# Two graph attention layers over gathered neighbour lists, with dense fallback

A Trainium2 kernel in Tile, and a series of changes to it. Each change is traced through the code, then its result is given.

The fast path ranks nodes by degree, lists each node's neighbours in `SLOTS[t]` padded slots, and gathers neighbour rows by indirect DMA into a ring of `RING + MORE` = 19 slots; indices of padded slots are out of bounds, so their rows are skipped. For each tile of 128 nodes the Vector engine forms logits and a softmax with its maximum, the Scalar engine takes the softmax's exponentials and builds scaled diagonals or scales rows, and the Tensor engine sums weighted rows in PSUM before projection, residual and layer norm. Three ring tiles, `held`, serve as setup and layer-0 scratch and join the ring for layer 1. Coroutines and timed events fix the program order of four engines, and tracked dependencies insert the semaphores. `checks` writes `flag` for graphs whose lists do not fit, for which a dense general path exists.

## The inputs

The reference program's inputs, by name, type and shape:

~~~text
x: float32 [8, 2048, 256]
adj: int32 [2048, 2048]
L0_gnn_W1: float32 [256, 256]
L0_gnn_W2: float32 [256, 256]
L0_gnn_W3: float32 [256, 256]
L1_gnn_W: float32 [256, 256]
L1_gnn_a: float32 [128]
~~~

## The kernel

This version passes the check below. Parts that the changes do not touch are left out, as marked.

~~~python
import math
from collections import deque
from contextlib import ExitStack
from functools import partial
from heapq import heappop, heappush
import concourse.bass as bass
import concourse.tile as tile
from concourse import mybir
from concourse.bass import ts
from concourse.masks import make_identity
from concourse._compat import with_exitstack
F32 = mybir.dt.float32
BF16 = mybir.dt.bfloat16
I32 = mybir.dt.int32
I16 = mybir.dt.int16
I8 = mybir.dt.int8
AF = mybir.ActivationFunctionType
ALU = mybir.AluOpType
AX = mybir.AxisListType
PSUM = bass.MemoryType.PSUM
AT = bass.IndirectOffsetOnAxis
P = 128
ALPHA = 0.2
EPS = 1e-5
H = 4
D = 64
MASKED = -127.0
DOWN = 2.0**-60
UP = 2.0**60
LOWEST = -3.0e38
SLOTS = (36, 23, 22, 20, 20, 19, 18, 17, 17, 16, 16, 15, 14, 14, 13, 11)
MAIN = 26
EXTRA = SLOTS[0] - MAIN
CHUNK = 2
RING = 16
MORE = 3
SPLIT = 16
LATE = 6
SLACK = (9, 4)
AHEAD = 2
SHARE = 5
FAR = float(2**16)
class Weights:
    def __init__(self, nc, const, tmp, ps_tile, w1, w2, w3, wq, a, C, tag, homes=None):
        KC = C // P
        self.ident = const.tile([P, P], F32, tag="ident", name=f"{tag}ident")
        make_identity(nc, self.ident)
        self.mhalf = const.tile([P, 1], F32, tag="mhalf", name=f"{tag}mhalf")
        nc.gpsimd.memset(self.mhalf, -0.5)
        self.roots = const.tile([P, 2], F32, tag="roots", name=f"{tag}roots")
        nc.gpsimd.memset(self.roots[:, 0:1], EPS)
        nc.gpsimd.memset(self.roots[:, 1:2], -math.log(2.0) / 3.0)
        if homes is None:
            homes = [const.tile([P, KC, C], F32, tag=n, name=f"{tag}{n}_sb") for n in ("A", "w3")]
        self.A, self.w3 = homes
        self.sqs = const.tile([P, KC, C + 3 * H], F32, tag="wqs", name=f"{tag}wqs")
        self.wqs = self.sqs[:, :, H:]
        a_bc = const.tile([P, 2 * D], F32, tag="a_bc", name=f"{tag}a_bc")
        w12 = tmp.tile([P, 2, KC, C], F32, tag="t", name=f"{tag}w12")
# ... lines 60 to 65 left out
    def products(self):
        nc, tmp, ps_tile, C, tag = self.of
        w12, a_bc = self.given
        KC = C // P
        wT = tmp.tile([P, 2, KC, C], F32, tag="t", name=f"{tag}wT")
# ... lines 71 to 90 left out
        for k in range(KC):
            for j in range(2):
                prod = tmp.tile([P, H, D], F32, tag="t", name=f"{tag}wa_{k}_{j}")
# ... lines 94 to 103 left out
    def rows_of(self, nc, const, j, C):
        self.wd = const.tile([P, C // P, P], F32, tag="wd", name="wd")
        nc.gpsimd.memset(self.wd, 0.0)
        for k in range(C // P):
            nc.vector.tensor_copy(
                self.wd[:, k, :].rearrange("p (h r) -> p h r", h=H)[:, :, 0],
                self.wqs[:, k, C + (1 - j) * H : C + (2 - j) * H],
            )
# ... lines 112 to 124 left out
):
    nc = tc.nc
    B, N, C = x.shape
    NT = N // P
    KC = C // P
    HB = B // 2
    HC = HB * C
    MOST = 2 + MAIN // 2 + EXTRA
    HG = HB * H
    HW = HC // 2
    CD = C + H
    QW = 2 * CD
    offs = [sum(SLOTS[:t]) for t in range(NT)]
    total = sum(SLOTS)
    const = ctx.enter_context(tc.tile_pool(name="const", bufs=1))
    ring = ctx.enter_context(tc.tile_pool(name="ring", bufs=RING + MORE))
    xrp = ctx.enter_context(tc.tile_pool(name="xres", bufs=4))
    wp = ctx.enter_context(tc.tile_pool(name="wide", bufs=4))
    ep = ctx.enter_context(tc.tile_pool(name="e", bufs=3))
    dp = ctx.enter_context(tc.tile_pool(name="diag", bufs=4))
    sp = ctx.enter_context(tc.tile_pool(name="small", bufs=4))
    ps = ctx.enter_context(tc.tile_pool(name="ps", bufs=4, space=PSUM))
    psa = ctx.enter_context(tc.tile_pool(name="psa", bufs=4, space=PSUM))
    def ps_tile(name):
        return ps.tile([P, 512], F32, tag="ps", name=name)
    def acc_tile(name):
        return psa.tile([P, 512], F32, tag="acc", name=name)
    def ring_tile(name):
        return ring.tile([P, CHUNK * 2 * QW], F32, tag="ring", name=name)
    def wide_tile(name):
        return wp.tile([P, 2 * QW], F32, tag="t", name=name)
    def gather(dst, table, index):
        nc.gpsimd.indirect_dma_start(
            out=dst, out_offset=None, in_=table, in_offset=AT(ap=index, axis=0),
            bounds_check=table.shape[0] - 1, oob_is_err=False,
        )
    def scatter(group, table, index, src):
        nc.gpsimd.engine_nop()
        ins = nc.gpsimd.indirect_dma_start(
            out=table, out_offset=AT(ap=index, axis=0), in_=src, in_offset=None
        )
        tc.declare_no_dep(ins.ins, group=group, reason="no row is written twice")
        tc.add_to_no_dep_group(group, ins.ins)
    xg = [tc.dram_tile([N, HC], F32, name=f"xg_{h}") for h in range(2)]
    edges = tc.dram_tile([N, N], I16, name="edges")
    x1s = [tc.dram_tile([N, HC], F32, name=f"x1s_{h}") for h in range(2)]
    qg = [tc.dram_tile([N, 2 * QW], F32, name=f"qg_{h}") for h in range(2)]
    own_d = [tc.dram_tile([N, HG], F32, name=f"own_{h}") for h in range(2)]
    nc.scalar.preload_act_table_set("natural_log_exp_and_others")
    setup = tc.manual_schedule()
    setup.__enter__()
    held = [ring_tile(f"held_{i}") for i in range(MORE)]
    kept = held[2][:, : 2 * KC * C].rearrange("p (i k c) -> p i k c", i=2, k=KC)
    q_rows = held[2][:, 2 * KC * C :][:, : 2 * (QW + 2 * H)].rearrange("p (r w) -> p r w", r=2)
    w = Weights(nc, const, wp, ps_tile, w1, w2, w3, wq, a, C, "", (kept[:, 0], kept[:, 1]))
    ident = w.ident
    g_rows = held[0][:, : 2 * HC].rearrange("p (i c) -> p i c", i=2)
    xo_rows, hs_rows = held[1][:, :HC], held[1][:, HC : 2 * HC]
    for r in held[:2]:
        nc.gpsimd.memset(r[:, 2 * HC :], 0.0)
    twice = const.tile([P, 64], F32, tag="twice", name="twice")
    nc.vector.tensor_tensor(twice, ident[:, :64], ident[:, 64:], ALU.add)
    adjs = []
    for it in range(NT):
        r = ring_tile(f"adj_{it}")
        nc.sync.dma_start(r[:, :N].bitcast(I32), adj[ts(it, P), :])
        adjs.append(r)
    count = xrp.tile([P, N], I16, tag="xr", name="count")
    nc.gpsimd.iota(count, pattern=[[1, N]], base=1, channel_multiplier=0)
    ids = const.tile([P, NT], F32, tag="ids", name="ids")
    nc.gpsimd.iota(
        ids, pattern=[[P, NT]], base=0, channel_multiplier=1, allow_small_or_imprecise_dtypes=True
    )
    one = const.tile([P, 1], F32, tag="one", name="one")
    nc.gpsimd.memset(one, 1.0)
    ones = const.tile([P, P], F32, tag="ones", name="ones")
    nc.gpsimd.memset(ones, 1.0)
    deg = const.tile([P, NT], F32, tag="deg", name="deg")
    junk = hs_rows.bitcast(BF16)[:, :N]
    def numbered(r):
        v = r.bitcast(I16)[:, :N]
        nc.vector.scalar_tensor_tensor(v, r[:, :N].bitcast(I32), 0.0, count, ALU.is_gt, ALU.mult)
        return v
    which = g_rows.rearrange("p i c -> p (i c)")[:, : NT * P].rearrange("p (t d) -> p t d", t=NT)
    spare = q_rows.rearrange("p r w -> p (r w)")
    row, below, above, upto, all_of = (spare[:, ts(i, P)] for i in range(5))
    nc.gpsimd.iota(
        row, pattern=[[1, P]], base=0, channel_multiplier=0, allow_small_or_imprecise_dtypes=True
    )
    nc.vector.tensor_scalar(below, row, ids[:, 0:1], None, ALU.is_gt)
# ... lines 215 to 237 left out
    rank = const.tile([P, NT], F32, tag="rank", name="rank")
# ... lines 239 to 259 left out
    low = const.tile([P, NT], F32, tag="low", name="low")
# ... lines 261 to 289 left out
    ranked = const.tile([P, 2, NT], F32, tag="ranked", name="ranked")
# ... lines 291 to 293 left out
    order = const.tile([P, NT], I32, tag="order", name="order")
    nc.vector.tensor_copy(order, ranked[:, 0, :])
    degs = ranked[:, 1, :]
    orderR = const.tile([P, NT, 2], I32, tag="orderR", name="orderR")
    orderP = const.tile([P, NT, 2], I32, tag="orderP", name="orderP")
    half = const.tile([P, NT, 2], F32, tag="half", name="half")
    oidx = const.tile([P, 2, 2, NT, 2], I32, tag="oidx", name="oidx")
    idx = const.tile([P, total], I32, tag="idx", name="idx")
    neg = const.tile([P, total], F32, tag="neg", name="neg")
# ... lines 303 to 306 left out
    for r in range(2):
        rr = slice(64 * r, 64 * r + 64)
        pr = ps_tile(f"ps_half_{r}")[:, :NT]
        for c in range(2):
            nc.tensor.matmul(
                pr[64 * c : 64 * c + 64],
                lhsT=ident[rr, rr],
                rhs=ranked[rr, 0, :],
                start=True,
                stop=True,
                tile_position=(64 * r, 64 * c),
            )
        nc.vector.tensor_copy(orderR[:, :, r], pr)
# ... lines 320 to 323 left out
    def checks():
        worst = wide_tile("worst")[:, :P]
        nc.vector.memset(worst, 0.0)
        found, known = bad[:, NT + 1 : NT + 2], bad[:, NT + 2 : NT + 3]
        nc.vector.tensor_scalar(bad[:, :NT], degs, 0.5, None, ALU.is_lt)
        listless = wide_tile("listless")[:, :total]
        nc.vector.tensor_scalar(listless, neg, 0.0, 0.0, ALU.is_lt, ALU.add, accum_out=found)
        nc.vector.tensor_reduce(known, degs, AX.X, ALU.add)
        nc.vector.tensor_tensor(known, known, found, ALU.add)
        nc.vector.tensor_reduce(found, deg, AX.X, ALU.max)
        nc.vector.tensor_scalar(found, found, float(P), None, ALU.is_ge)
        nc.vector.tensor_scalar(bad[:, NT : NT + 1], known, float(total), None, ALU.not_equal)
        nc.vector.tensor_tensor(
            bad[:, NT : NT + 1], bad[:, NT : NT + 1], bad[:, NT + 3 : NT + 4], ALU.max
        )
        nc.vector.tensor_tensor(bad[:, NT : NT + 1], bad[:, NT : NT + 1], found, ALU.max)
        nc.vector.tensor_reduce(worst[:, 0:1], bad[:, : NT + 1], AX.X, ALU.max)
        yield
        pb = ps_tile("ps_bad")
        nc.tensor.transpose(pb[:, :P], worst, ident)
        yield
        most = const.tile([P, 1], F32, tag="most", name="most")
        nc.vector.tensor_reduce(most[0:1, :], pb[0:1, :P], AX.X, ALU.max)
        nc.vector.tensor_copy(flag, most[0:1, :])
        yield
        nc.vector.scalar_tensor_tensor(half, half, 2.0 * N, orderR, ALU.mult, ALU.add)
        for h in range(2):
            for j in range(2):
                nc.vector.tensor_scalar(
                    oidx[:, h, j], half, float((h * HB + j) * N), None, ALU.add
                )
    up = list(range(NT))[::-1]
    def root(mv, name):
        _, var = mv
        z = sp.tile([P, HB], F32, tag="z", name=f"z_{name}", bufs=2)
        nc.scalar.activation(z, var, AF.Ln, bias=w.roots[:, 0:1], scale=1.0 / C)
        nc.scalar.activation(z, z, AF.Exp, bias=w.roots[:, 1:2], scale=-0.5)
        return z
    def factors(mv, z, name):
        mean, var = mv
        rstd = sp.tile([P, HB], F32, tag="rstd", name=f"rstd_{name}")
# ... lines 365 to 369 left out
        nmr = sp.tile([P, HB], F32, tag="nmr", name=f"nmr_{name}")
        nc.vector.scalar_tensor_tensor(nmr, mean, -1.0, rstd, ALU.mult, ALU.mult)
        return rstd, nmr
    def normalise(dst, y, b, rstd, nmr):
        nc.scalar.activation(
            dst[:, b, :], y[:, b, :], AF.Identity,
            bias=nmr[:, b : b + 1], scale=rstd[:, b : b + 1],
        )
    def due(distance, stage, *args):
        heappush(events, (clock[0] + distance, len(stamps), partial(stage, *args)))
        stamps.append(None)
    def turn(src, name, dst):
        for i in range(2):
            pt = ps_tile(f"ps_t_{name}_{i}")
            for j in range(4):
                nc.tensor.transpose(pt[:, ts(j, P)], src[:, ts(4 * i + j, P)], ident)
            due(2, nc.scalar.copy, dst[:, ts(i, 512)], pt)
# ... lines 387 to 399 left out
    class Part:
        def __init__(self, at, K, extra):
            self.at, self.K, self.extra = at, K, extra
            self.main = K - extra
            self.wide = self.main + (EXTRA if extra else 0)
            self.plan = [[at + self.main]] if extra else []
            for k in range(0, self.main, CHUNK):
                self.plan.append([at + i for i in range(k, min(k + CHUNK, self.main))])
        def where(self, k):
            c, i = divmod(k, CHUNK)
            return c + self.extra, i
# ... lines 411 to 440 left out
    def chunk_job(u, i, c):
        cols = u.parts[i].plan[c]
        n = len(cols)
        r = ring_tile(f"s_{u.name}_{i}_{c}")
        table = (xg, qg)[u.layer][u.h]
        rows = r[:, : CHUNK * table.shape[1]].rearrange("p (s w) -> p s w", s=CHUNK)
        for i_, k in enumerate(cols):
            o = offs[u.t] + k
            gather(rows[:, i_, :], table[:, :], idx[:, o : o + 1])
        u.chunks[i].append((rows, n, clock[0]))
    def pump():
        while jobs and credits[0] > 0 and jobs[0][0]():
            credits[0] -= 1
            jobs.popleft()[1]()
    listed = [False] * NT
    loaded = {}
    def list_job(t):
        r = ring_tile(f"nb_{t}")
        if t in up[:3]:
            gather(r[:, :N].bitcast(I32), adj, order[:, t : t + 1])
        else:
            gather(r.bitcast(I16)[:, :N], edges[:, :], order[:, t : t + 1])
        loaded[t] = r
    def neighbours(t):
        K, o = SLOTS[t], offs[t]
        while t not in loaded:
            yield
        at = clock[0] + 4
        while clock[0] < at:
            yield
        v = loaded[t].bitcast(I16)[:, :N]
        if t in up[:3]:
            numbered(loaded[t])
        blocks = 16 if K > 19 else 12
        some = sp.tile([P, 128], F32, tag="some", name=f"some_{t}", bufs=1)[:, : 8 * blocks]
        for i in range(blocks):
            nc.vector.max(some[:, ts(i, 8)], v[:, N * i // blocks : N * (i + 1) // blocks])
            if i % 8 == 7:
                yield
        if t in up[:3]:
            nc.scalar.activation(
                loaded[t][:, N // 2 :], loaded[t].bitcast(I32)[:, N // 2 :], AF.Copy, scale=0.0
            )
        credits[0] += 1
        rounds = -(-K // 8)
        m = sp.tile([P, 40], F32, tag="m", name=f"m_{t}", bufs=2)
        for i in range(rounds):
            nc.vector.max(m[:, ts(i, 8)], some)
            if i + 1 < rounds:
                nc.vector.match_replace(some, m[:, ts(i, 8)], some, 0.0)
            yield
        nc.vector.tensor_scalar(neg[:, o : o + K], m[:, :K], 0.5, LOWEST, ALU.is_lt, ALU.mult)
        far = sp.tile([P, 40], F32, tag="far", name=f"far_{t}", bufs=2)[:, :K]
        nc.vector.tensor_scalar(far, m[:, :K], 0.5, FAR, ALU.is_lt, ALU.mult)
        nc.vector.scalar_tensor_tensor(
            idx[:, o : o + K], m[:, :K], 1.0, far, ALU.subtract, ALU.add
        )
        listed[t] = True
        if t == 0:
            yield from extras(m, o)
    one_of, of_one = ones, w.given[1]
    place = const.tile([P, EXTRA], F32, tag="place", name="place")
    bad = const.tile([P, NT + 4], F32, tag="bad", name="bad")
    numbered_extras = [False]
    def pause(n):
        at = clock[0] + n
        while clock[0] < at:
            yield
    def extras(m, o):
# ... lines 510 to 512 left out
        F, G = F[:, : EXTRA + 2], G[:, : EXTRA + 2]
# ... lines 514 to 550 left out
    def own_rows(u):
        u.xo = xo_rows
        gather(u.xo, xg[u.h][:, :], order[:, u.t : u.t + 1])
    def before0(u):
# ... lines 555 to 557 left out
        u.xr = xrp.tile([P, 2, HW], F32, tag="xr", name=f"xr_{u.name}")
        for r in range(2):
            for c in range(2):
                nc.sync.dma_start(
                    u.xr[64 * c : 64 * c + 64, r, :], xo[64 * r : 64 * r + 64, ts(c, HW)]
                )
        for _ in range(4):
            yield
        xT = wide_tile(f"xT_{u.name}")
        turn(xo, f"x_{u.name}", xT)
        u.turned = True
        for _ in range(4):
            yield
        while scored[0] < u.index - 1:
            yield
        u.g = g_rows[:, u.index % 2, :]
        project(
            xT, w.A, f"g_{u.name}", 2, lambda i, pp: nc.scalar.copy(u.g[:, ts(i, 512)], pp)
        )
        for _ in range(5):
            yield
        u.ready = True
    def dots(u, rows, others, into):
        for b in range(HB):
            jt = sp.tile([P, C], BF16, tag="j", name=f"j_{u.name}_{clock[0]}_{b}", bufs=4)
            nc.vector.tensor_tensor_reduce(
                out=jt,
                in0=rows[:, ts(b, C)],
                in1=others(b),
                scale=1.0,
                scalar=0.0,
                op0=ALU.mult,
                op1=ALU.add,
                accum_out=into(b),
            )
    def logits0(u):
        while not u.ready:
            yield 0
        for i, part in enumerate(u.parts):
            n, o = f"{u.name}_{i}", offs[u.t] + part.at
            K = part.wide
            if i == 0:
                both = ep.tile([P, 2, HB, MOST], F32, tag="e", name=f"e_{n}")
# ... lines 601 to 603 left out
            for k in range(part.main):
                if i == 0 and k == part.main - 4 and u.parts[-1].extra:
                    due(0, spread_g, u)
                c, s = part.where(k)
                while len(u.chunks[i]) <= c:
                    yield 0
                while clock[0] < u.chunks[i][c][2] + 3:
                    yield 0
                dots(
                    u,
                    u.chunks[i][c][0][:, s, :],
                    lambda b: u.g[:, ts(b, C)],
                    lambda b, k=k: e[:, b, 1 + k : 2 + k],
                )
                yield 1
            while part.extra and not u.placed:
                yield 0
            p = e[:, :, 1 : 1 + K]
            nc.vector.scalar_tensor_tensor(p, p, ALPHA, p, ALU.mult, ALU.max)
            nc.vector.tensor_tensor(
                p, p, neg[:, o : o + K].unsqueeze(1).to_broadcast([P, HB, K]), ALU.add
            )
            v = p
            if i:
                v = e[:, :, : 1 + K]
                nc.vector.tensor_copy(e[:, :, 0], u.m[0])
            m = sp.tile([P, HG], F32, tag="m1", name=f"m_{n}")[:, :HB]
            u.m.append(m)
            nc.vector.tensor_reduce(m, v, AX.X, ALU.max)
            nc.vector.tensor_tensor(
                v, v, m.unsqueeze(2).to_broadcast([P, HB, v.shape[2]]), ALU.subtract
            )
            due(2, nc.scalar.activation, v, v, AF.Exp)
            due(4, weights0, u, i, K, e, m)
            yield 0
    def spread_g(u):
        u.gx = [ps_tile(f"ps_gx_{u.name}_{i}") for i in range(2)]
        for i in range(2):
            nc.tensor.matmul(
                u.gx[i], lhsT=one_of, rhs=u.g[:, ts(i, 512)], start=True, stop=True
            )
    def extra_logits0(u, i, e):
# ... lines 646 to 652 left out
        ex = ex.rearrange("p (b k) -> p b k", b=HB)
        dots(
            u,
            u.chunks[i][0][0][:, 0, :],
            lambda b: u.gx[b // 2][:, ts(b % 2, C)],
            lambda b: x[:, b : b + 1],
        )
        nc.vector.tensor_tensor(
            ex,
            x.unsqueeze(2).to_broadcast([P, HB, EXTRA]),
            place.unsqueeze(1).to_broadcast([P, HB, EXTRA]),
            ALU.mult,
        )
        def to_rows():
            pe = ps_tile(f"ps_xe_{u.name}")[:, : HB * EXTRA]
            nc.tensor.matmul(
                pe, lhsT=of_one, rhs=b[:, 16 : 16 + HB * EXTRA], start=True, stop=True
            )
            due(2, into_place, pe)
        def into_place(pe):
            nc.vector.tensor_copy(
                e[:, :, 1 + main : 1 + main + EXTRA], pe.rearrange("p (b k) -> p b k", b=HB)
            )
            u.placed = True
        due(1, to_rows)
        yield 1
    def weights0(u, i, K, e, m):
        p = v = e[:, :, 1 : 1 + K]
        sm = sp.tile([P, HG], F32, tag="s1", name=f"s_{u.name}_{i}")[:, :HB]
        if i:
            v = e[:, :, 1 : 2 + K]
            nc.vector.tensor_tensor(e[:, :, 1 + K], e[:, :, 0], u.s[0], ALU.mult)
        nc.vector.tensor_reduce(sm, v, AX.X, ALU.add)
        if i == len(u.parts) - 1:
            nc.vector.reciprocal(sm, sm)
            v = e[:, :, : 1 + K] if i else p
            nc.vector.tensor_tensor(
                v, v, sm.unsqueeze(2).to_broadcast([P, HB, v.shape[2]]), ALU.mult
            )
            if i:
                due(2, spread_shares, u, e[:, :, 0])
            if u.parts[i].extra:
                due(2, extra_weights0, u, p[:, :, K - EXTRA :])
        u.s.append(sm)
# ... lines 697 to 700 left out
        def select():
            b = wide_tile(f"xw_{u.name}")
            x, wx = b[:, 16 : 16 + HB * EXTRA].rearrange("p (b k) -> p b k", b=HB), b[:, :HB]
            nc.vector.tensor_tensor(
                x, pw, place.unsqueeze(1).to_broadcast([P, HB, EXTRA]), ALU.mult
            )
            nc.vector.tensor_reduce(wx, x, AX.X, ALU.add)
            u.wx = wx
        due(2, select)
    def spread_shares(u, f):
        G = 2 if u.layer == 0 else HG // 2
        fs = sp.tile([P, 2, G], F32, tag=f"f{u.layer}", name=f"f_{u.name}", bufs=2 - u.layer)
# ... lines 713 to 725 left out
        u.fs = fs
    def add_slot(acc, k, K, rows, diag):
        for j in range(1 if diag is None else 2):
            for c in range(2):
                for r in range(2):
                    rr = slice(64 * r, 64 * r + 64)
                    if diag is None:
                        out, lhsT = acc[r][64 * c : 64 * c + 64, :], ident[rr, rr]
                        rhs = rows[rr, ts(c, 2 * CD)].rearrange("p (j w) -> p j w", j=2)[:, :, :C]
                    else:
                        out, lhsT = acc[r][64 * c : 64 * c + 64, ts(j, C)], diag[rr, 2 * c + j, :]
                        rhs = rows[rr, ts(2 * c + j, C)]
                    nc.tensor.matmul(
                        out,
                        lhsT=lhsT,
                        rhs=rhs,
                        start=(k == 0 and j == 0),
                        stop=(k == K - 1 and (j == 1 or diag is None)),
                        tile_position=(64 * r, 64 * c),
                    )
    def add_extra(acc, rows, lhsT, width):
        for r in range(2):
            for j in range(2 * C // width):
                for c in range(2):
                    rhs = rows[:, ts(2 * c + j, C)]
                    if width > C:
                        rhs = rows[:, ts(c, 2 * CD)].rearrange("p (j w) -> p j w", j=2)[:, :, :C]
                    nc.tensor.matmul(
                        acc[r][64 * c : 64 * c + 64, ts(j, width)],
                        lhsT=lhsT(r, c, j),
                        rhs=rhs,
                        start=False,
                        stop=(j == 2 * C // width - 1),
                        tile_position=(0, 64 * c),
                    )
    def weighted():
        for u in units:
            for i, part in enumerate(u.parts):
                while u.p[i] is None:
                    yield 0
                if u.layer == 1:
                    yield from scaled(u, i, part)
                    continue
                for k in range(part.main):
                    diag = dp.tile([P, HB, 64], F32, tag="dg", name=f"dg_{u.name}_{i}_{k}")
                    for b in range(HB):
                        nc.scalar.activation(
                            diag[:, b, :], twice, AF.Copy, scale=u.p[i][:, b, k : k + 1]
                        )
                    u.diags.append(diag)
                    yield 1
                if part.extra:
                    while u.wx is None:
                        yield 0
                    both = []
                    for r in range(2):
                        both.append(
                            dp.tile([P, HB, 64], F32, tag="dg", name=f"dg_{u.name}_x_{r}")
                        )
                        for b in range(HB):
                            nc.scalar.activation(
                                both[r][:, b, :], of_one[:, ts(r, 64)], AF.Copy,
                                scale=u.wx[:, b : b + 1],
                            )
                    u.diags.append(both)
                    yield 1
    def scaled(u, i, part):
        chunks = -(-part.main // CHUNK)
        def rows_of(c):
            rows, n, _ = u.chunks[i][c]
            v = rows[:, :n, :].rearrange("p s (b w) -> p (s b) w", b=HB)
            return n * HB, v[:, :, :C].rearrange("p a (g d) -> p a g d", d=D)
        def operands(c, p):
            n, v = rows_of(c + part.extra)
            pv = p[:, c * CHUNK : c * CHUNK + n // HB, :]
            return n, v, pv.rearrange("p k (b g) -> p (k b) g", b=HB)
        def by_columns(c, a):
            _, v, pv = operands(c, u.ps[i])
            for g in range(H):
                nc.scalar.activation(
                    v[:, a, g, :], v[:, a, g, :], AF.Copy, scale=pv[:, a, g : g + 1]
                )
# ... lines 808 to 818 left out
        if part.extra:
# ... lines 820 to 823 left out
            nc.vector.tensor_tensor(
                v, v, wx.unsqueeze(3).to_broadcast([P, n, H, D]), ALU.mult
            )
            u.done[i] = chunks + 1
            yield 1
    def sums0(u):
        u.accs = []
        for i, part in enumerate(u.parts):
            acc = None
            for k in range(part.K):
                while len(u.diags) <= part.at + k:
                    yield 0
                if acc is None:
                    acc = [acc_tile(f"acc_{u.name}_{i}_{r}") for r in range(2)]
                diag = u.diags[part.at + k]
                c, s = part.where(k) if k < part.main else (0, 0)
                rows, n, _ = u.chunks[i][c]
                if k < part.main:
                    add_slot(acc, k, part.K, rows[:, s, :], diag)
                else:
                    add_extra(
                        acc, rows[:, 0, :], lambda r, c, j: diag[r][:, 2 * c + j, :], C
                    )
                if s == n - 1:
                    credits[0] += 1
                if i == 1 and k == 4:
                    u.hs = hs_rows
                    for r in range(2):
                        for j in range(2):
                            nc.scalar.activation(
                                u.hs[:, ts(2 * r + j, C)], u.accs[0][r][:, ts(j, C)], AF.Copy,
                                scale=u.fs[:, r, j : j + 1],
                            )
                yield 1
            u.accs.append(acc)
    def after0(u):
        h, t, n = u.h, u.t, u.name
        def whole():
            if len(u.parts) == 2:
                for r in range(2):
                    v = u.hs[:, ts(r, HW)]
                    nc.vector.tensor_tensor(v, v, u.accs[1][r], ALU.add)
            else:
                u.hs = hs_rows
                for r in range(2):
                    nc.scalar.copy(u.hs[:, ts(r, HW)], u.accs[0][r])
        def turn_h():
            u.hT = wide_tile(f"hT_{n}")
            turn(u.hs, f"h_{n}", u.hT)
        def project_h():
            u.y = wide_tile(f"y0_{n}")[:, :HC]
            u.yb = u.y.rearrange("p (b c) -> p b c", b=HB)
            u.st = sp.tile([P, 2, nc.vector.BN_STATS_DIM], F32, tag="st", name=f"st_{n}")
            project(u.hT, w.w3, f"h_{n}", 3, residual)
        def residual(i, pp):
            nc.vector.scalar_tensor_tensor(
                u.y[:, ts(i, 512)], pp, 0.0, u.xr[:, i, :], ALU.max, ALU.add
            )
            nc.vector.bn_stats(
# ... lines 883 to 889 left out
        def roots():
            u.z = root(u.mv, n)
            due(2, scales)
        def scales():
            u.scales = factors(u.mv, u.z, n)
            due(2, norms, 0)
            due(3, norms, 2)
        def norms(b0):
            for b in (b0, b0 + 1):
                normalise(u.yb, u.yb, b, *u.scales)
            if b0:
                nc.sync.dma_start(x1s[h][ts(t, P), :], u.y)
                due(2, turn_x)
        def turn_x():
            u.x1T = wide_tile(f"x1T_{n}")
            turn(u.y, f"x1_{n}", u.x1T)
            due(4, queries, 0)
            due(6, queries, 1)
# ... lines 908 to 926 left out
        def own_terms():
            for c in range(2):
                for j in range(2):
                    nc.sync.dma_start(
                        own_d[h][ts(t, P), ts(2 * c + j, H)].rearrange("(r p) g -> p r g", r=2),
                        u.qrow[64 * c : 64 * c + 64, :, j * (QW + H) : j * (QW + H) + H],
                    )
            late.append((clock[0] + 1, store))
        def store():
# ... lines 936 to 943 left out
            if tabled[0] == 2 * NT:
                credits[0] += MORE
        split = len(u.parts) == 2
        at = 4 if split else 2
        due(at, whole)
        due(at + 2, turn_h)
        due(at + 6, project_h)
    def before1(u):
        h, t = u.h, u.t
        u.own = sp.tile([P, HG], F32, tag="own", name=f"own_{u.name}")
        nc.sync.dma_start(u.own, own_d[h][ts(t, P), :])
        u.ready = True
        yield
    def logits1(u):
        while not u.ready:
            yield 0
        for i, part in enumerate(u.parts):
            n = f"{u.name}_{i}"
            so = u.own.rearrange("p (b g) -> p b g", b=HB)
            e = ep.tile([P, part.wide + 2 * i, HG], F32, tag="e", name=f"e_{n}")
            for c in range(len(part.plan)):
                while len(u.chunks[i]) <= c:
                    yield 0
                while clock[0] < u.chunks[i][c][2] + 5:
# ... lines 968 to 984 left out
            yield 0
    def extra_logits1(u, i, e, rows):
        k, wide = i + u.parts[i].main, [P, EXTRA, HG]
        b = wide_tile(f"xe_{u.name}")
# ... lines 989 to 999 left out
        def to_rows():
            pe = ps_tile(f"ps_xe_{u.name}")[:, : EXTRA * HG]
            nc.tensor.matmul(pe, lhsT=of_one, rhs=ex, start=True, stop=True)
            due(2, into_place, pe)
        def into_place(pe):
            nc.vector.tensor_tensor(
                e[:, k : k + EXTRA, :],
                pe.rearrange("p (k c) -> p k c", k=EXTRA),
                u.own.unsqueeze(1).to_broadcast(wide),
                ALU.add,
            )
            u.placed = True
        due(1, to_rows)
    def maxima1(u, i, part, e):
        K = part.wide
# ... lines 1015 to 1022 left out
        m = sp.tile([P, HG], F32, tag="m1", name=f"m1_{n}")
# ... lines 1024 to 1030 left out
    def weights1(u, i, part, e):
# ... lines 1032 to 1037 left out
        sm = sp.tile([P, HG], F32, tag="s1", name=f"s1_{n}")
# ... lines 1039 to 1042 left out
            def normal(dst, src):
                nc.vector.tensor_tensor(
                    dst, src, sm.unsqueeze(1).to_broadcast([P, src.shape[1], HG]), ALU.mult
                )
# ... lines 1047 to 1078 left out
    def share_of_first(u):
        u.v = wide_tile(f"v_{u.name}")[:, :HC]
        for r in range(2):
            nc.vector.tensor_tensor(
                u.v[:, ts(r, HW)].rearrange("p (a d) -> p a d", d=D),
                u.accs[0][r].rearrange("p (a d) -> p a d", d=D),
                u.fs[:, r, :].unsqueeze(2).to_broadcast([P, HG // 2, D]),
                ALU.mult,
            )
    def sums1(u):
        u.xr = xrp.tile([P, 2, HW], F32, tag="xr", name=f"xr_{u.name}")
# ... lines 1090 to 1110 left out
    def after1(u):
# ... lines 1112 to 1114 left out
        u.st = sp.tile([P, 2, nc.vector.BN_STATS_DIM], F32, tag="st", name=f"st_{n}")
        split = len(u.parts) == 2
        def whole():
            u.r = u.accs[-1]
            if split:
                u.r = [u.v[:, ts(r, HW)] for r in range(2)]
                for r in range(2):
                    nc.vector.tensor_tensor(u.r[r], u.r[r], u.accs[1][r], ALU.add)
        def exponentials():
            u.ex = wide_tile(f"ex_{n}")[:, :HC]
            for r in range(2):
                nc.scalar.activation(u.ex[:, ts(r, HW)], u.r[r], AF.Exp)
        def below():
            nc.scalar.activation(u.ex, u.ex, AF.Relu, bias=one, scale=-1.0)
        def less():
            nc.vector.tensor_tensor(u.xf, u.xf, u.ex, ALU.subtract)
# ... lines 1131 to 1141 left out
        def roots():
            u.z = root(u.mv, n)
            due(2, scales)
        def scales():
            u.scales = factors(u.mv, u.z, n)
            due(2, norms, 0)
            due(3, norms, 2)
        def norms(b0):
            if b0 == 0:
                u.o = wide_tile(f"o_{n}")[:, :HC].rearrange("p (b c) -> p b c", b=HB)
            for b in (b0, b0 + 1):
                normalise(u.o, u.yb, b, *u.scales)
            if b0:
                late.append((clock[0] + LATE, store))
        def store():
            for r in range(2):
                for j in range(2):
                    scatter(
                        "out",
                        out.rearrange("b n c -> (b n) c"),
                        oidx[:, h, j, t, r : r + 1],
                        u.o[:, 2 * r + j, :],
                    )
# ... lines 1165 to 1197 left out
    def all_logits():
        for u in units:
            yield from logits[u.layer](u)
            scored[0] += 1
# ... lines 1202 to 1205 left out
    def tick(limit):
# ... lines 1207 to 1211 left out
        pump()
        while late and late[0][0] <= clock[0]:
            late.popleft()[1]()
        while events and events[0][0] <= clock[0]:
            heappop(events)[2]()
        if drawn[0] < AHEAD:
# ... lines 1218 to 1221 left out
        for queue in queues:
            for _ in range(min(len(queue), 2)):
                if queue and next(queue[0], queue) is queue:
                    queue.popleft()
        clock[0] += 1
    ordered = tc.manual_schedule(
        engines={mybir.EngineType.DVE, mybir.EngineType.Activation, mybir.EngineType.PE}
    )
    ordered.__enter__()
    jobs.popleft()[1]()
    credits[0] -= 1
    for t in up[:3]:
        lists.append(neighbours(t))
    for u in units[:3]:
        starts.append(before[u.layer](u))
    for j, u in enumerate(units):
        begun = False
        if 0 < j and j + 2 < NT:
            lists.append(neighbours(up[j + 2]))
        if j == NT:
            ends.append(checks())
        ends_of = [u.K - part.at - part.K for part in u.parts]
        follow = [part.K for part in u.parts[1:] + units[min(j + 1, len(units) - 1)].parts[:1]]
        while len(ends) > 1:
            tick(0)
        if 2 <= j < 10:
            b, i = divmod(j - 2, 2)
            n = ts(i, N // 2)
            nc.gpsimd.dma_start(xg[1][n, ts(b, C)], x[HB + b, n])
        opened[0] = j
        left = float(u.K)
        for share in sums[u.layer](u):
            ahead[0] -= share
# ... lines 1255 to 1278 left out
):
    nc = tc.nc
    B, N, C = x.shape
    NT = N // P
    KC = C // P
    NCH = N // 512
    const = ctx.enter_context(tc.tile_pool(name="gconst", bufs=1))
    maskp = ctx.enter_context(tc.tile_pool(name="gmask", bufs=1))
    xp = ctx.enter_context(tc.tile_pool(name="gxrow", bufs=NT))
    widep = ctx.enter_context(tc.tile_pool(name="gwide", bufs=2 * H))
    valp = ctx.enter_context(tc.tile_pool(name="gval", bufs=1))
    tp = ctx.enter_context(tc.tile_pool(name="gt", bufs=4))
    ptp = ctx.enter_context(tc.tile_pool(name="gpT", bufs=2))
    ep = ctx.enter_context(tc.tile_pool(name="gepi", bufs=2))
    sp = ctx.enter_context(tc.tile_pool(name="gsmall", bufs=8))
    ps = ctx.enter_context(tc.tile_pool(name="gps", bufs=3, space=PSUM))
    psa = ctx.enter_context(tc.tile_pool(name="gpsa", bufs=2, space=PSUM))
    def ps_tile(name):
        return ps.tile([P, 1024], F32, tag="ps", name=name)
    def wide_tile(name):
        return widep.tile([P, N], F32, tag="wide", name=name)
# ... lines 1300 to 1303 left out
    mask = maskp.tile([P, NT, N], I8, tag="mask", name="gmask")
    for it in range(NT):
        t = tp.tile([P, N], I32, tag="t", name=f"gadj_{it}")
        nc.scalar.dma_start(t, adj[ts(it, P), :])
        nc.vector.tensor_scalar(mask[:, it, :], t, 0.0, MASKED, ALU.is_le, ALU.mult)
    def batch(b):
        xrows = []
        for it in range(NT):
            t = xp.tile([P, C], F32, tag="x", name=f"gx_{it}")
            nc.sync.dma_start(t, x[b, ts(it, P), :])
            xrows.append(t)
        def transpose_rows(dst, name):
            for g in range(NT // 4):
                pt = ps_tile(f"gps_x_{name}_{g}").rearrange("p (k n) -> p k n", k=KC)
                for j in range(4):
                    for k in range(KC):
                        nc.tensor.transpose(
                            pt[:, k, ts(j, P)], xrows[4 * g + j][:, ts(k, P)], ident
                        )
                nc.vector.tensor_copy(dst[0][:, ts(g, 512)], pt[:, 0, :])
                nc.scalar.copy(dst[1][:, ts(g, 512)], pt[:, 1, :])
        def transpose_p(t, name):
            pT = ptp.tile([P, NT, P], F32, tag="pT", name=f"gpT_{name}")
            for half in range(2):
                pt = ps_tile(f"gps_t_{name}_{half}").rearrange("p (j n) -> p j n", n=P)
                for j in range(8):
                    nc.tensor.transpose(pt[:, j, :], t[:, ts(half * 8 + j, P)], ident)
                nc.scalar.copy(pT[:, ts(half, 8), :], pt)
            return pT
        def masked_max(t, it, name):
            mx = sp.tile([P, 1], F32, tag="mx", name=f"gmx_{name}")
# ... lines 1335 to 1344 left out
            nm = sp.tile([P, 1], F32, tag="nm", name=f"gnm_{name}")
            nc.vector.tensor_scalar_mul(nm, mx, -1.0)
            return nm
        def layernorm(y, dst, name):
            st = sp.tile([P, nc.vector.BN_STATS_DIM], F32, tag="st", name=f"gst_{name}")
            nc.vector.bn_stats(st, y)
            mv = sp.tile([P, nc.vector.BN_AGGR_DIM], F32, tag="mv", name=f"gmv_{name}")
            nc.vector.bn_aggr(mv, st)
            rstd = sp.tile([P, 1], F32, tag="rstd", name=f"grstd_{name}")
            nc.gpsimd.tensor_scalar_add(rstd, mv[:, 1:2], EPS)
            nc.gpsimd.tensor_tensor(rstd, rstd, w.mhalf, ALU.pow)
            nc.vector.tensor_scalar(dst, y, mv[:, 0:1], rstd, ALU.subtract, ALU.mult)
# ... lines 1357 to 1372 left out
        h3 = valp.tile([P, NT, C], F32, tag="val", name="gh3")
# ... lines 1374 to 1385 left out
        for it in range(NT):
            t = tp.tile([P, N], F32, tag="t", name=f"gt0_{it}")
# ... lines 1388 to 1401 left out
            sm = sp.tile([P, 1], F32, tag="sm0", name=f"gsm0_{it}")
            nc.scalar.activation(t, t, AF.Exp, bias=nm, accum_out=sm)
            pT = transpose_p(t, f"0_{it}")
            acc = psa.tile([P, 512], F32, tag="acc", name=f"gacc0_{it}")[:, :C]
# ... lines 1406 to 1409 left out
            rs = sp.tile([P, 1], F32, tag="rs0", name=f"grs0_{it}")
            nc.vector.reciprocal(rs, sm)
            u = ep.tile([P, C], F32, tag="u", name=f"gu0_{it}")
            nc.scalar.activation(u, acc, AF.Relu, scale=rs)
            y = ep.tile([P, C], F32, tag="y", name=f"gy0_{it}")
# ... lines 1415 to 1418 left out
        dT = tp.tile([P, N], F32, tag="t", name="gdT")
# ... lines 1420 to 1431 left out
        q = valp.tile([P, NT, C], F32, tag="val", name="gq")
        s = sp.tile([P, NT, H], F32, tag="s", name="gs", bufs=1)
# ... lines 1434 to 1454 left out
        for it in range(NT):
            sm = sp.tile([P, H], F32, tag="sm1", name=f"gsm1_{it}")
            acc = psa.tile([P, 512], F32, tag="acc", name=f"gacc1_{it}")[:, :C]
            for h in range(H):
                t = tp.tile([P, N], F32, tag="t", name=f"gt1_{it}_{h}")
# ... lines 1460 to 1473 left out
            rs = sp.tile([P, H], F32, tag="rs1", name=f"grs1_{it}")
            nc.vector.reciprocal(rs, sm)
            u = ep.tile([P, C], F32, tag="u", name=f"gu1_{it}")
# ... lines 1477 to 1482 left out
            n = ep.tile([P, C], F32, tag="n", name=f"gn_{it}")
            nc.vector.tensor_scalar_min(n, u, 0.0)
            nc.scalar.activation(n, n, AF.Exp)
            y = ep.tile([P, C], F32, tag="y", name=f"gy1_{it}")
# ... lines 1487 to 1504 left out
):
    nc = tc.nc
    flagp = ctx.enter_context(tc.tile_pool(name="flag", bufs=1))
    flag = flagp.tile([1, 1], I32, tag="flag", name="flag")
# ... lines 1509 to 1514 left out
_INS = ["x", "adj", "L0_gnn_W1", "L0_gnn_W2", "L0_gnn_W3", "L1_gnn_W", "L1_gnn_a"]
def kernel(**inputs):
# ... lines 1517 to 1523 left out
    for name in _INS:
        v = _np.ascontiguousarray(inputs[name])
        arrays[f"in_{name}_dram"] = v
        args.append(
            nc.dram_tensor(
# ... lines 1529 to 1532 left out
    args.append(nc.dram_tensor("out_0_dram", shape, F32, kind="ExternalOutput").ap())
# ... lines 1534 to 1538 left out
~~~

## The check

Each version is built for the chip and then run in the instruction-level simulator with its race detector on. The run must end, and the outputs must be finite and agree with the reference within bounds. A version can fail by a data race (a PSUM bank conflict among them), a semaphore race, a deadlock, NaN or inf, wrong values, a read of memory that it has not written, or a refusal by the build. The simulator fills memory that was never written with NaN and refuses most reads of bytes that still belong to an earlier tile. Tile gives a tile its slot at its first write; tiles of one tag take their slots in the order in which the code first writes them, while other ready work may be reordered; a deadlock over slots is found when the kernel is built.

## Change 1, to the kernel above

~~~diff
--- before.py
+++ after.py
@@ -180,8 +180,6 @@
     ident = w.ident
     g_rows = held[0][:, : 2 * HC].rearrange("p (i c) -> p i c", i=2)
     xo_rows, hs_rows = held[1][:, :HC], held[1][:, HC : 2 * HC]
-    for r in held[:2]:
-        nc.gpsimd.memset(r[:, 2 * HC :], 0.0)
     twice = const.tile([P, 64], F32, tag="twice", name="twice")
     nc.vector.tensor_tensor(twice, ident[:, :64], ident[:, 64:], ALU.add)
     adjs = []
@@ -577,7 +575,7 @@
         for _ in range(5):
             yield
         u.ready = True
-    def dots(u, rows, others, into):
+    def dots(u, rows, others, into, first=0.0):
         for b in range(HB):
             jt = sp.tile([P, C], BF16, tag="j", name=f"j_{u.name}_{clock[0]}_{b}", bufs=4)
             nc.vector.tensor_tensor_reduce(
@@ -585,7 +583,7 @@
                 in0=rows[:, ts(b, C)],
                 in1=others(b),
                 scale=1.0,
-                scalar=0.0,
+                scalar=first,
                 op0=ALU.mult,
                 op1=ALU.add,
                 accum_out=into(b),
@@ -614,15 +612,13 @@
                     u.chunks[i][c][0][:, s, :],
                     lambda b: u.g[:, ts(b, C)],
                     lambda b, k=k: e[:, b, 1 + k : 2 + k],
+                    neg[:, o + k : o + k + 1],
                 )
                 yield 1
             while part.extra and not u.placed:
                 yield 0
             p = e[:, :, 1 : 1 + K]
             nc.vector.scalar_tensor_tensor(p, p, ALPHA, p, ALU.mult, ALU.max)
-            nc.vector.tensor_tensor(
-                p, p, neg[:, o : o + K].unsqueeze(1).to_broadcast([P, HB, K]), ALU.add
-            )
             v = p
             if i:
                 v = e[:, :, : 1 + K]
@@ -670,8 +666,12 @@
             )
             due(2, into_place, pe)
         def into_place(pe):
-            nc.vector.tensor_copy(
-                e[:, :, 1 + main : 1 + main + EXTRA], pe.rearrange("p (b k) -> p b k", b=HB)
+            o = offs[u.t] + u.parts[i].at + main
+            nc.vector.tensor_tensor(
+                e[:, :, 1 + main : 1 + main + EXTRA],
+                pe.rearrange("p (b k) -> p b k", b=HB),
+                neg[:, o : o + EXTRA].unsqueeze(1).to_broadcast([P, HB, EXTRA]),
+                ALU.add,
             )
             u.placed = True
         due(1, to_rows)
@@ -743,7 +743,9 @@
                         stop=(k == K - 1 and (j == 1 or diag is None)),
                         tile_position=(64 * r, 64 * c),
                     )
-    def add_extra(acc, rows, lhsT, width):
+    def joined(u):
+        return u.h == 0 and len(u.parts) == 2
+    def add_extra(acc, rows, lhsT, width, last=True):
         for r in range(2):
             for j in range(2 * C // width):
                 for c in range(2):
@@ -755,7 +757,7 @@
                         lhsT=lhsT(r, c, j),
                         rhs=rhs,
                         start=False,
-                        stop=(j == 2 * C // width - 1),
+                        stop=(last and j == 2 * C // width - 1),
                         tile_position=(0, 64 * c),
                     )
     def weighted():
@@ -838,11 +840,12 @@
                 diag = u.diags[part.at + k]
                 c, s = part.where(k) if k < part.main else (0, 0)
                 rows, n, _ = u.chunks[i][c]
+                last = not (i == 1 and joined(u))
                 if k < part.main:
-                    add_slot(acc, k, part.K, rows[:, s, :], diag)
+                    add_slot(acc, k, part.K + (not last), rows[:, s, :], diag)
                 else:
                     add_extra(
-                        acc, rows[:, 0, :], lambda r, c, j: diag[r][:, 2 * c + j, :], C
+                        acc, rows[:, 0, :], lambda r, c, j: diag[r][:, 2 * c + j, :], C, last
                     )
                 if s == n - 1:
                     credits[0] += 1
@@ -858,8 +861,22 @@
             u.accs.append(acc)
     def after0(u):
         h, t, n = u.h, u.t, u.name
+        def join():
+            for r in range(2):
+                for c in range(2):
+                    nc.tensor.matmul(
+                        u.accs[1][r][64 * c : 64 * c + 64, :],
+                        lhsT=ident[:, ts(c, 64)],
+                        rhs=u.hs[:, ts(r, HW)],
+                        start=False,
+                        stop=True,
+                        tile_position=(0, 64 * c),
+                    )
         def whole():
-            if len(u.parts) == 2:
+            if joined(u):
+                for r in range(2):
+                    nc.scalar.copy(u.hs[:, ts(r, HW)], u.accs[1][r])
+            elif len(u.parts) == 2:
                 for r in range(2):
                     v = u.hs[:, ts(r, HW)]
                     nc.vector.tensor_tensor(v, v, u.accs[1][r], ALU.add)
@@ -945,6 +962,8 @@
                 credits[0] += MORE
         split = len(u.parts) == 2
         at = 4 if split else 2
+        if joined(u):
+            due(0, join)
         due(at, whole)
         due(at + 2, turn_h)
         due(at + 6, project_h)
~~~

The change drops the memset of the tails of `held[:2]`, seeds `dots` with `neg` before the leaky step, and, for split units with `h == 0`, adds `u.hs` into `u.accs[1]` by identity matmuls. Two things are to be checked: whether no column past `2 * HC` is read from those slots before something writes it, and whether `join` accumulates onto the finished sums of `u.accs[1]`.

`HC` is 1024 and `QW` is 520, so a ring tile has `CHUNK * 2 * QW` = 2080 columns, while `g_rows` and `hs_rows` end at column 2048 and `xo_rows` at 1024. Of the printed lines only the removed `nc.gpsimd.memset(r[:, 2 * HC :], 0.0)` writes columns 2048 to 2079 there. These slots go to the ring once `held` has had its last use as scratch, for layer 1. A layer-1 row is 1040 wide, so the second row of an `s_{u.name}_{i}_{c}` tile spans 1040 to 2079. A padded slot's index is -1 + `FAR` = 65535, past row 2047, so `gather` skips it and the old bytes stay. Its last batch entry fills columns 1820 to 2079: the final 32 are the never-written tail, which layer 1 reads as NaN, and a weight of zero cannot cancel NaN.

`join` is sound: `part.K + (not last)` withholds `stop` in part 1, the matmuls carry `start=False`, and `ident[:, ts(c, 64)]` selects rows 64c to 64c + 63 of `u.hs`. The NaN comes from the tail alone.

Verdict: it produces NaN or inf.

Result: the version produced NaN or inf.

~~~text
NonfiniteError: s_1_0_15_0_2_19036 has 8 nan elements, 0.1953125%
~~~

## Change 2, to the kernel above

~~~diff
--- before.py
+++ after.py
@@ -577,7 +577,7 @@
         for _ in range(5):
             yield
         u.ready = True
-    def dots(u, rows, others, into):
+    def dots(u, rows, others, into, first=0.0):
         for b in range(HB):
             jt = sp.tile([P, C], BF16, tag="j", name=f"j_{u.name}_{clock[0]}_{b}", bufs=4)
             nc.vector.tensor_tensor_reduce(
@@ -585,7 +585,7 @@
                 in0=rows[:, ts(b, C)],
                 in1=others(b),
                 scale=1.0,
-                scalar=0.0,
+                scalar=first,
                 op0=ALU.mult,
                 op1=ALU.add,
                 accum_out=into(b),
@@ -614,15 +614,13 @@
                     u.chunks[i][c][0][:, s, :],
                     lambda b: u.g[:, ts(b, C)],
                     lambda b, k=k: e[:, b, 1 + k : 2 + k],
+                    neg[:, o + k : o + k + 1],
                 )
                 yield 1
             while part.extra and not u.placed:
                 yield 0
             p = e[:, :, 1 : 1 + K]
             nc.vector.scalar_tensor_tensor(p, p, ALPHA, p, ALU.mult, ALU.max)
-            nc.vector.tensor_tensor(
-                p, p, neg[:, o : o + K].unsqueeze(1).to_broadcast([P, HB, K]), ALU.add
-            )
             v = p
             if i:
                 v = e[:, :, : 1 + K]
@@ -670,8 +668,12 @@
             )
             due(2, into_place, pe)
         def into_place(pe):
-            nc.vector.tensor_copy(
-                e[:, :, 1 + main : 1 + main + EXTRA], pe.rearrange("p (b k) -> p b k", b=HB)
+            o = offs[u.t] + u.parts[i].at + main
+            nc.vector.tensor_tensor(
+                e[:, :, 1 + main : 1 + main + EXTRA],
+                pe.rearrange("p (b k) -> p b k", b=HB),
+                neg[:, o : o + EXTRA].unsqueeze(1).to_broadcast([P, HB, EXTRA]),
+                ALU.add,
             )
             u.placed = True
         due(1, to_rows)
@@ -743,7 +745,9 @@
                         stop=(k == K - 1 and (j == 1 or diag is None)),
                         tile_position=(64 * r, 64 * c),
                     )
-    def add_extra(acc, rows, lhsT, width):
+    def joined(u):
+        return u.h == 0 and len(u.parts) == 2
+    def add_extra(acc, rows, lhsT, width, last=True):
         for r in range(2):
             for j in range(2 * C // width):
                 for c in range(2):
@@ -755,7 +759,7 @@
                         lhsT=lhsT(r, c, j),
                         rhs=rhs,
                         start=False,
-                        stop=(j == 2 * C // width - 1),
+                        stop=(last and j == 2 * C // width - 1),
                         tile_position=(0, 64 * c),
                     )
     def weighted():
@@ -838,11 +842,12 @@
                 diag = u.diags[part.at + k]
                 c, s = part.where(k) if k < part.main else (0, 0)
                 rows, n, _ = u.chunks[i][c]
+                last = not (i == 1 and joined(u))
                 if k < part.main:
-                    add_slot(acc, k, part.K, rows[:, s, :], diag)
+                    add_slot(acc, k, part.K + (not last), rows[:, s, :], diag)
                 else:
                     add_extra(
-                        acc, rows[:, 0, :], lambda r, c, j: diag[r][:, 2 * c + j, :], C
+                        acc, rows[:, 0, :], lambda r, c, j: diag[r][:, 2 * c + j, :], C, last
                     )
                 if s == n - 1:
                     credits[0] += 1
@@ -858,8 +863,22 @@
             u.accs.append(acc)
     def after0(u):
         h, t, n = u.h, u.t, u.name
+        def join():
+            for r in range(2):
+                for c in range(2):
+                    nc.tensor.matmul(
+                        u.accs[1][r][64 * c : 64 * c + 64, :],
+                        lhsT=ident[:, ts(c, 64)],
+                        rhs=u.hs[:, ts(r, HW)],
+                        start=False,
+                        stop=True,
+                        tile_position=(0, 64 * c),
+                    )
         def whole():
-            if len(u.parts) == 2:
+            if joined(u):
+                for r in range(2):
+                    nc.scalar.copy(u.hs[:, ts(r, HW)], u.accs[1][r])
+            elif len(u.parts) == 2:
                 for r in range(2):
                     v = u.hs[:, ts(r, HW)]
                     nc.vector.tensor_tensor(v, v, u.accs[1][r], ALU.add)
@@ -945,6 +964,8 @@
                 credits[0] += MORE
         split = len(u.parts) == 2
         at = 4 if split else 2
+        if joined(u):
+            due(0, join)
         due(at, whole)
         due(at + 2, turn_h)
         due(at + 6, project_h)
~~~

The change seeds `dots` with `neg`, adds `neg` to the extras in `into_place`, and lets `join` add `u.hs` into `u.accs[1]` on the tensor engine for split units with `h == 0`. Two things are to be checked: whether a masked slot still gets zero weight with `neg` added before the `ALPHA` step, and whether `join` extends an intact accumulation in `u.accs[1]`.

A padded column of `neg` is `LOWEST` = -3.0e38 and a listed one is zero; `first` starts each dot product from it. The finite product vanishes beside -3.0e38, the `ALPHA` step takes max(-6e37, -3.0e38) = -6e37, both inside float32's 3.4e38, and `Exp` after subtracting the maximum gives zero. For the extras `dots` keeps `first=0.0`, and `into_place` adds `neg` from `offs[u.t] + u.parts[i].at + main`, the ten extra columns that the removed add also covered. Each slot gets its mask once.

Part 1 opens its banks with `start=(k == 0 and j == 0)`; `part.K + (not last)` and `last` keep every `stop` false. `j` 0 and 1 write all 512 columns of both 64-partition halves. The Trainium skill's page "PSUM — Partial Sum Buffer" says a matmul without `first_mm` adds where the written bit is set, so `join` adds. `ident[:, ts(c, 64)]` picks rows 64c to 64c + 63 of `u.hs`, filled at `k == 4`. `join` is due at 0 and `whole` at 4, so the copy reads a closed group.

Verdict: it passes the check.

Result: the version passed the check.

## Change 3, to the kernel above

~~~diff
--- before.py
+++ after.py
@@ -336,7 +336,6 @@
         nc.vector.tensor_tensor(
             bad[:, NT : NT + 1], bad[:, NT : NT + 1], bad[:, NT + 3 : NT + 4], ALU.max
         )
-        nc.vector.tensor_tensor(bad[:, NT : NT + 1], bad[:, NT : NT + 1], found, ALU.max)
         nc.vector.tensor_reduce(worst[:, 0:1], bad[:, : NT + 1], AX.X, ALU.max)
         yield
         pb = ps_tile("ps_bad")
~~~

The change removes from `checks` the `ALU.max` that merges the test of `deg` against `P`, held in `found`, into `bad[:, NT : NT + 1]`. Two things are to be checked: whether every graph with a degree of `P` or more is still flagged by other entries of `bad` or computed rightly without it, and whether `known` takes the `listless` count before `found` is overwritten.

`found` after the `is_ge` line is one only where `deg` reaches `P` = 128, so on every other graph the removed `ALU.max` merged zeros into entries that are never negative. A graph whose lists fit has degrees of at most 36, so it is one of those. For a degree of 128 or more that `degs` carries, `known` decides; the lines that fill `degs` are left out. Each tile adds its degree plus its padded slots; a list cannot hold more neighbours than its node's degree, so where `degs` holds that degree this is never below `SLOTS[t]`. A degree of 128 against at most 36 slots adds at least 92 too many, so `known` differs from `total` = 291 and `ALU.not_equal` sets `bad[:, NT : NT + 1]`. A position left without a degree is caught by `ALU.is_lt` with 0.5.

The listless count is written into `found` by `accum_out`, then read by `nc.vector.tensor_tensor(known, known, found, ALU.add)`, and only afterwards does `nc.vector.tensor_reduce(found, deg, AX.X, ALU.max)` overwrite it. All three stand in that order on the Vector engine, and the tracked read and write of the same bytes are ordered by semaphores. The final reduction takes `bad[:, : NT + 1]`, which excludes `found`, so `flag` keeps its meaning.

Verdict: it passes the check.

Result: the version passed the check.

## Change 4, on top of change 2

~~~diff
--- before.py
+++ after.py
@@ -180,8 +180,6 @@
     ident = w.ident
     g_rows = held[0][:, : 2 * HC].rearrange("p (i c) -> p i c", i=2)
     xo_rows, hs_rows = held[1][:, :HC], held[1][:, HC : 2 * HC]
-    for r in held[:2]:
-        nc.gpsimd.memset(r[:, 2 * HC :], 0.0)
     twice = const.tile([P, 64], F32, tag="twice", name="twice")
     nc.vector.tensor_tensor(twice, ident[:, :64], ident[:, 64:], ALU.add)
     adjs = []
@@ -614,13 +612,15 @@
                     u.chunks[i][c][0][:, s, :],
                     lambda b: u.g[:, ts(b, C)],
                     lambda b, k=k: e[:, b, 1 + k : 2 + k],
-                    neg[:, o + k : o + k + 1],
                 )
                 yield 1
             while part.extra and not u.placed:
                 yield 0
             p = e[:, :, 1 : 1 + K]
             nc.vector.scalar_tensor_tensor(p, p, ALPHA, p, ALU.mult, ALU.max)
+            nc.vector.tensor_tensor(
+                p, p, neg[:, o : o + K].unsqueeze(1).to_broadcast([P, HB, K]), ALU.add
+            )
             v = p
             if i:
                 v = e[:, :, : 1 + K]
~~~

The change drops the memset of the tails of `held[:2]` and moves the main slots' `neg` from the `dots` seed to an add over all of `p`, leaving the add in `into_place`. Two things are to be checked: whether no column past `2 * HC` is read from those slots unwritten, and whether extras that receive `neg` in both places still yield correct, finite weights.

A ring tile has 2080 columns, and the views of `held[0]` and `held[1]` end at 2048. Layer 1 rows are 1040 wide, so a skipped second row in one of these slots exposes the 32 unwritten tail columns. That is a fault, but the slots join the ring only after the layer-0 logits. Layer-0 rows are 1024 wide and end at 2048.

`into_place` adds `neg` to the extras of `e`, giving -3.0e38 in a padded one. The `ALPHA` step makes it max(-6e37, -3.0e38) = -6e37. The restored add covers `neg[:, o : o + K]` with `K = part.wide`, the extras included: -6e37 - 3.0e38 = -3.6e38, beyond float32's -3.4e38, hence -inf. The next `tensor_reduce` over `v` reads it from `e`, in layer 0, before the tail can be met. On a chip `Exp` would turn this infinity into a zero weight: the Trainium skill's page "ScalarE: Activation LUTs" gives `exp` of -Inf as 0. The simulator's finiteness rule stops there.

Verdict: it produces NaN or inf.

Result: the version produced NaN or inf.

~~~text
NonfiniteError: e_0_0_0_0_9061 has 4824 nonfinite elements, 39.2578125%
~~~
